# A change to a kernel

A Trainium2 kernel in Tile. Each change is traced through the code before it is run; then its result is given, and at the end why.

## The inputs

From the reference program:

~~~python
kernel_name = 'mk_adaln_ffn_d2_seqx_r8_5d5998'
~~~

The reference program's inputs, by name, type and shape:

~~~text
x: float32 [64, 32, 512]
itok_B_8_3872: int32 [64]
itok_B_2_6: int32 [64]
L0_cond_log_dt: float32 [32]
L0_cond_C: float32 [32, 64, 2]
L0_cond_log_A_real: float32 [32, 64]
L0_cond_A_imag: float32 [32, 64]
L0_cond_D: float32 [32]
L0_ffn_weight: float32 [512, 512]
L0_ffn_lora_A: float32 [8, 512, 16]
L0_ffn_lora_B: float32 [8, 16, 512]
L0_ffn_gw1: float32 [32, 512]
L0_ffn_gb1: float32 [32]
L0_ffn_ln_gamma: float32 [32]
L0_ffn_ln_beta: float32 [32]
L0_ffn_gw2: float32 [8, 32]
L0_ffn_gb2: float32 [8]
L1_cond_W_gate: float32 [1376, 512]
L1_cond_W_up: float32 [1376, 512]
L1_cond_W_down: float32 [512, 1376]
L1_cond_A_gate: float32 [1, 16, 16, 512]
L1_cond_B_gate: float32 [1, 16, 1376, 16]
L1_cond_A_up: float32 [1, 16, 16, 512]
L1_cond_B_up: float32 [1, 16, 1376, 16]
L1_cond_A_down: float32 [1, 16, 16, 1376]
L1_cond_B_down: float32 [1, 16, 512, 16]
L1_ffn_gate_w: float32 [16, 512]
L1_ffn_w_gate_up: float32 [16, 256, 512]
L1_ffn_w_down: float32 [16, 512, 128]
L1_ffn_shared_w_gate_up: float32 [1024, 512]
L1_ffn_shared_w_down: float32 [512, 512]
~~~

## The kernel

This version passes the check below. Parts that the changes do not touch are left out, as marked.

~~~python
from contextlib import ExitStack
import numpy as np
import concourse.bass as bass
import concourse.tile as tile
from concourse import mybir
from concourse._compat import with_exitstack
F32 = mybir.dt.float32
I32 = mybir.dt.int32
AF = mybir.ActivationFunctionType
ALU = mybir.AluOpType
AX = mybir.AxisListType
PSUM = bass.MemoryType.PSUM
DRAM = bass.MemoryType.DRAM
P = 128
B, H, L = 64, 32, 512
NS = 64
TB, NTB = 512, 4
HB = TB // B
NC = L // P
NT = B * H // P
E0, R0, G0 = 8, 16, 32
CAP = int(3.0 * B * H / E0)
F, NF = 1376, 11
E1 = 16
NS1 = 4
NTE = 47
NA, NB = 16, 32
NQ = NA + NB
KW = 640
SLOT = 1536
GB = 8
NG, TG = B // GB, GB * H
HG = GB // 2
RK = 16
TW = HG * RK // 2
DW = L // 2 + 2 * TW
FP = NF * P
NJ = (NF + 1) // 2
NQ_A = NC + NJ
AW = 2 * RK * NQ_A
TWO_PI_HI = 6.28125
TWO_PI_LO = 2.0 * np.pi - 6.28125
LN2_HI = 0.693145751953125
LN2_LO = np.log(2.0) - 0.693145751953125
MAGIC = 12582912.0
EDGE = 3.1415925
C_ID, C_ONE, C_POS, C_L, C_R = 0, 128, 256, 304, 308
C_SGN, C_B1, C_B2, C_IOTA = 310, 311, 315, 319
C_OWN = 335
C_HALF = 339
NCONST = 355
D_UP, D_COL, D_TOK = 0, 128, 256
NDISP = 272
def _constants():
# ... lines 55 to 70 left out
    for at, phase in ((C_B1, p < NS), (C_B2, p >= NS)):
# ... lines 72 to 82 left out
    d[:, D_TOK : D_TOK + NT] = b // HG * P + h * HG + b % HG
    return c, d
@with_exitstack
def kernel_body(ctx: ExitStack, tc: tile.TileContext, a: dict, out: bass.AP):
    nc = tc.nc
    mm, tt, ts = nc.tensor.matmul, nc.vector.tensor_tensor, nc.vector.tensor_scalar
    stt, red = nc.vector.scalar_tensor_tensor, nc.vector.tensor_reduce
    const = ctx.enter_context(tc.tile_pool(name="const", bufs=1))
    keep = ctx.enter_context(tc.tile_pool(name="keep", bufs=1, side="right"))
    dram = ctx.enter_context(tc.tile_pool(name="dram", bufs=1, space=DRAM))
    ps_mm = ctx.enter_context(tc.tile_pool(name="ps_mm", bufs=2, space=PSUM))
    ps_td = ctx.enter_context(tc.tile_pool(name="ps_td", bufs=2, space=PSUM))
    ps_acc = ctx.enter_context(tc.tile_pool(name="ps_acc", bufs=4, space=PSUM))
    def bank(pool, name):
        return pool.tile([P, TB], F32, tag="bank", name=name)
    def over(x, n):
        return x.unsqueeze(2).to_broadcast([x.shape[0], x.shape[1], n])
    def rows(x, n):
        return x.unsqueeze(1).to_broadcast([x.shape[0], n, x.shape[1]])
    cst = const.tile([P, NCONST], F32, name="cst")
    s4 = const.tile([P, 5, H], F32, name="s4")
    nc.sync.dma_start(s4, a["s4"])
    nc.sync.dma_start(cst, a["cst"])
    dsk = const.tile([1, H], F32, name="dsk")
    nc.gpsimd.dma_start(dsk, a["dskip"])
    ints = const.tile([P, 2, B], I32, name="ints")
    nc.gpsimd.dma_start(ints[:, 0, :], a["length"].partition_broadcast(P))
    nc.gpsimd.dma_start(ints[:, 1, :], a["lora_idx"].partition_broadcast(P))
    row0 = const.tile([P, 3 * G0 + E0], F32, name="row0")
    nc.gpsimd.dma_start(row0, a["row0"].partition_broadcast(P))
    gw2 = const.tile([G0, E0], F32, name="gw2")
    nc.gpsimd.dma_start(gw2, a["gw2"])
    ag = const.tile([P, NC, G0 + P], F32, name="ag")
    nc.gpsimd.dma_start(ag, a["ag"])
    gw = const.tile([P, NC, E1], F32, name="gw")
    nc.gpsimd.dma_start(gw, a["gw"])
    ident = cst[:, C_ID : C_ID + P]
    ones = cst[:, C_ONE : C_ONE + P]
    def col(i):
        return cst[:, i : i + 1]
    def top2(v, oh, best, low, pool):
        t, n = v.shape[1], v.shape[2]
        iota = rows(cst[:, C_IOTA : C_IOTA + n], t)
        at = pool.tile([P, t], F32, tag="top_at", name="top_at")
        cand = pool.tile([P, t, n], F32, tag="top_cand", name="top_cand")
        rest = pool.tile([P, t, n], F32, tag="top_rest", name="top_rest")
# ... lines 129 to 137 left out
    xall = keep.tile([P, NC, H, B], F32, name="xall")
# ... lines 139 to 143 left out
    wl0 = first.enter_context(tc.tile_pool(name="wl0", bufs=1))
    w0 = wl0.tile([P, NC + 1, L], F32, name="w0")
    nc.sync.dma_start(w0, a["w0"])
    kpad = dram.tile([H, KW], F32, name="kpad")
    with tc.tile_pool(name="kgen", bufs=1, side="right") as kg:
        def small(name, n=H):
            return kg.tile([P, n], F32, name=name)
        def exp_parts(x, n, name):
            k, r, m = small(f"k_{name}", n), small(f"r_{name}", n), small(f"m_{name}", n)
            s = kg.tile([P, n], I32, name=f"s_{name}")
# ... lines 154 to 187 left out
        th = kg.tile([P, H, NQ], F32, name="th")
        kk = kg.tile([P, H, NQ], F32, name="kk")
        dec = kg.tile([P, H, NQ], F32, name="dec")
        sn1 = kg.tile([P, H, NQ], F32, name="sn1")
        sn2 = kg.tile([P, H, NA], F32, name="sn2")
        th3, k3, sn3 = (kg.tile([P, 2, H], F32, name=x) for x in ("th3", "k3", "sn3"))
# ... lines 194 to 197 left out
        HH = H // 2
        def angles(hs):
            tt(th[:, hs, :], over(im[:, hs], NQ), rows(pos, HH), ALU.mult)
            sine(sn1[:, hs, :], th[:, hs, :], kk[:, hs, :], C_B1)
            sine(sn2[:, hs, :], th[:, hs, 0:NA], kk[:, hs, 0:NA], C_B2)
            tt(sn1[:, hs, NA:NQ], sn1[:, hs, NA:NQ], dec[:, hs, NA:NQ], ALU.mult)
# ... lines 204 to 223 left out
        tt(t0, t0, t1, ALU.add)
        nc.vector.reciprocal(rden, t0)
        ts(rden, rden, 2.0, None, ALU.mult)
        p_re, q_im = small("p_re"), small("q_im")
# ... lines 228 to 236 left out
        zero = kg.tile([H, P - 1], F32, name="zero")
        nc.vector.memset(zero, 0.0)
        nc.gpsimd.dma_start(kpad[:, 0 : P - 1], zero)
        ksb = kg.tile([P, H, NB], F32, name="ksb")
        def kernels(g):
# ... lines 242 to 246 left out
            product = tt(wk, wk, dec[:, hs, 0:NA], ALU.mult)
            kp = bank(ps_mm, f"kp_{g}")
            for i in range(HH):
                mm(kp[:NA, i * NB : (i + 1) * NB], wk[:, i, :], sn1[:, g * HH + i, NA:NQ], start=True, stop=True)
            nc.vector.tensor_copy(ksb[:NA, hs, :], kp[:NA, :].rearrange("a (h b) -> a h b", b=NB))
            done = tt(ksb[0:1, hs, 0], ksb[0:1, hs, 0], dsk[:, hs], ALU.add)
            nc.gpsimd.dma_start(
                kpad[hs, P - 1 : P - 1 + L].rearrange("h (a b) -> a h b", b=NB), ksb[:NA, hs, :]
            )
            return product, done
        product, _ = kernels(0)
        with tc.issue_after(product.ins):
            angles(slice(HH, H))
        _, done = kernels(1)
    cond = ExitStack()
    wcond = cond.enter_context(tc.tile_pool(name="wcond", bufs=1, side="right"))
    lora = cond.enter_context(tc.tile_pool(name="lora", bufs=2, side="right"))
    wc = wcond.tile([P, NF, 2 * L], F32, name="wc")
    wn = wcond.tile([P, NF, 2, DW], F32, name="wn")
    intf = const.tile([P, 2, B], F32, name="intf")
    mlen = const.tile([P, NC, B], F32, name="mlen")
    row_a, row_b = const.tile([P, B], I32, name="row_a"), const.tile([P, 2, NG], I32, name="row_b")
    own = const.tile([P, 2, NG], I32, name="own")
    rows_f = const.tile([P, B + 2 * NG], F32, name="rows_f")
    nc.gpsimd.dma_start(own, a["lora_own"])
    with tc.issue_after(done.ins):
        nc.vector.tensor_copy(intf, ints)
        for j in range(NC):
            ts(mlen[:, j, :], intf[:, 0, :], col(C_L + j), None, ALU.is_gt)
    def table_rows():
        ts(rows_f[:, 0:B], intf[:, 1, :], float(P), col(C_L), ALU.mult, ALU.add)
        nc.vector.tensor_copy(row_a, rows_f[:, 0:B])
        nc.vector.tensor_copy(rows_f[:, B:], own.rearrange("p k g -> p (k g)"))
        ts(rows_f[:, B:], rows_f[:, B:], float(RK), col(C_R), ALU.mult, ALU.add)
        nc.vector.tensor_copy(row_b.rearrange("p k g -> p (k g)"), rows_f[:, B:])
    def adapters(g):
        wa = lora.tile([P, GB, AW], F32, tag="wa", name=f"wa_{g}", bufs=1)
        for b in range(GB):
            at = bass.IndirectOffsetOnAxis(ap=row_a[:, g * GB + b : g * GB + b + 1], axis=0)
            last = nc.gpsimd.indirect_dma_start(wa[:, b, :], None, a[f"la{b // HG}"], at)
        wb = lora.tile([P, 2 * FP], F32, tag="wb", name=f"wb_{g}")
        wd = lora.tile([P, L], F32, tag="wd", name=f"wd_{g}")
        with tc.issue_after(last.ins):
            for which in range(2):
                at = bass.IndirectOffsetOnAxis(ap=row_b[:, which, g : g + 1], axis=0)
                nc.gpsimd.indirect_dma_start(wb[:, which * FP : (which + 1) * FP], None, a[f"lb{which}"], at)
            at = bass.IndirectOffsetOnAxis(ap=row_b[:, 0, g : g + 1], axis=0)
            nc.gpsimd.indirect_dma_start(wd, None, a["ld"], at)
        return wa.rearrange("p b (i q) -> p b i q", q=NQ_A), wb, wd
    x1d = dram.tile([NTB, P, NC, TB], F32, name="x1d")
    with tc.tile_pool(name="l0", bufs=1) as l0, tc.tile_pool(name="l0b", bufs=2) as l0b:
        hg = l0.tile([P, NT, G0], F32, name="hg")
        tmp = [l0.tile([P, 4, P], F32, name=f"tmp_{tb}") for tb in range(NTB)]
        for tb in range(NTB):
            yT = l0b.tile([P, NC, TB], F32, tag="yT", name=f"yT_{tb}")
            for hl in range(HB):
                h = tb * HB + hl
                if h % 2 == 0:
                    g = l0b.tile([P, 2, L], F32, tag="g", name=f"g_{h}", bufs=3)
                    load = nc.sync.dma_start(
                        g, bass.AP(tensor=kpad.tensor, offset=kpad.offset + h * KW, ap=[[1, P], [KW, 2], [1, L]])
                    )
                    if 4 <= h // 2 < 4 + NF:
                        j = h // 2 - 4
                        with tc.issue_after(load.ins):
                            nc.sync.dma_start(wc[:, j, :], a["cw"][j])
                            nc.sync.dma_start(wn[:, j, :, TW : TW + L // 2], a["cn"][j])
                y = bank(ps_mm, f"y_{h}")
                cols = slice(hl * B, (hl + 1) * B)
                for d in range(NC):
                    mm(
                        y[:, d * B : NC * B],
                        g[:, h % 2, d * P : (d + 1) * P],
# ... lines 320 to 324 left out
            if tb == 1:
                with tc.issue_after(kept.ins):
                    table_rows()
                got = [adapters(0)]
            for i in range(4):
                n = tb * 4 + i
                gt = bank(ps_td, f"gt_{n}")
                for c in range(NC):
                    mm(
                        gt[:, 0 : G0 + P],
                        yT[:, c, i * P : (i + 1) * P],
# ... lines 336 to 339 left out
                tt(hg[:, n, :], gt[:, 0:G0], row0[:, 0:G0], ALU.add)
                nc.scalar.copy(tmp[tb][:, i, :], gt[:, G0 : G0 + P])
            for o in range(NC):
                ps = bank(ps_acc, f"main_{tb}_{o}")
                for c in range(NC):
                    mm(
                        ps,
                        w0[:, c, o * P : (o + 1) * P],
# ... lines 348 to 352 left out
        mu, var, rstd, nw = (l0.tile([P, NT], F32, name=x) for x in ("mu", "var", "rstd", "nw"))
        sq = l0b.tile([P, TB], F32, tag="tw", name="sq").rearrange("p (n g) -> p n g", g=G0)
# ... lines 355 to 360 left out
        nc.scalar.activation(rstd, var, AF.Sqrt)
        nc.vector.reciprocal(rstd, rstd)
        tt(nw, rstd, rstd, ALU.mult)
        tt(nw, nw, var, ALU.mult)
# ... lines 365 to 369 left out
        ts(hg, hg, 0.0, None, ALU.max)
        gp = bank(ps_mm, "gates")
        for tb in range(NTB):
            tr = bank(ps_td, f"hgT_{tb}")
            for i in range(4):
                nc.tensor.transpose(tr[:G0, i * P : (i + 1) * P], hg[:, tb * 4 + i, :], ident)
            hT = l0b.tile([P, TB], F32, tag="tw", name=f"hT_{tb}")
            nc.vector.tensor_copy(hT[:G0], tr[:G0, :])
            for i in range(4):
                n = tb * 4 + i
                mm(gp[:, n * E0 : (n + 1) * E0], hT[:G0, i * P : (i + 1) * P], gw2, start=True, stop=True)
        gates = l0.tile([P, NT, E0], F32, name="gates_sb")
        tt(gates, gp[:, 0 : NT * E0].rearrange("p (n e) -> p n e", e=E0), rows(row0[:, 3 * G0 :], NT), ALU.add)
        oh, best = l0.tile([P, 2, NT, E0], F32, name="oh0"), l0.tile([P, 2, NT], F32, name="best0")
        top2(gates, oh, best, -1e30, l0)
        sg = l0.tile([P, 2, NT], F32, name="sg0")
        tt(sg[:, 1, :], best[:, 1, :], best[:, 0, :], ALU.subtract)
        nc.scalar.activation(sg[:, 1, :], sg[:, 1, :], AF.Exp)
        ts(sg[:, 0, :], sg[:, 1, :], 1.0, None, ALU.add)
        nc.vector.reciprocal(sg[:, 0, :], sg[:, 0, :])
        tt(sg[:, 1, :], sg[:, 1, :], sg[:, 0, :], ALU.mult)
        cn = bank(ps_mm, "counts")
        for n in range(NT):
            mm(cn[:, 0 : 2 * E0], ones, oh[:, :, n, :], start=(n == 0), stop=(n == NT - 1))
        allowed = l0.tile([P, 2, E0], F32, name="allowed")
        ts(
# ... lines 396 to 405 left out
        wgt = l0.tile([P, NT * E0], F32, name="wgt")
        tt(wgt, oh[:, 0, :, :].rearrange("p n e -> p (n e)"), oh[:, 1, :, :].rearrange("p n e -> p (n e)"), ALU.add)
        for tb in range(NTB):
            flat = tmp[tb].rearrange("p i (e r) -> p (i e) r", r=R0)
            tt(flat, flat, over(wgt[:, tb * 4 * E0 : (tb + 1) * 4 * E0], R0), ALU.mult)
            tr = bank(ps_td, f"tmpT_{tb}")
            for i in range(4):
                nc.tensor.transpose(tr[:, i * P : (i + 1) * P], tmp[tb][:, i, :], ident)
            tw = l0b.tile([P, TB], F32, tag="tw", name=f"tw_{tb}")
            nc.scalar.copy(tw, tr)
            for o in range(NC):
                ps = bank(ps_acc, f"lora_{tb}_{o}")
                mm(ps, w0[:, NC, o * P : (o + 1) * P], tw, start=True, stop=True)
                tt(xT[tb][:, o, :], xT[tb][:, o, :], ps, ALU.add)
            nc.gpsimd.dma_start(x1d[tb], xT[tb])
    first.close()
    zd = dram.tile([NT * P, L], F32, name="zd")
    yd = dram.tile([NTE * P, L], F32, name="yd")
    wshared = ctx.enter_context(tc.tile_pool(name="wshared", bufs=1))
    sw = [wshared.tile([P, SLOT], F32, name=f"sw_{j}") for j in range(NS1)]
    for j in range(NS1):
        nc.sync.dma_start(sw[j], a["sw"][j])
    glu = ctx.enter_context(tc.tile_pool(name="glu", bufs=2))
    rt = ctx.enter_context(tc.tile_pool(name="rt", bufs=1))
    disp = rt.tile([P, NDISP], F32, name="disp")
    nc.gpsimd.dma_start(disp, a["disp"])
    lg = rt.tile([P, NT, E1], F32, name="lg")
    oh = rt.tile([P, 2, NT, E1], F32, name="oh")
    best, shr = rt.tile([P, 2, NT], F32, name="best"), rt.tile([P, 2, NT], F32, name="shr")
    mx, sm = rt.tile([P, NT], F32, name="mx"), rt.tile([P, NT], F32, name="sm")
    both = rt.tile([P, NT, E1], F32, name="both")
    posi = rt.tile([P, 2, NT], I32, name="posi")
    tok = rt.tile([P, NTE + 1], I32, name="tok")
    of_tile = rt.tile([1, NTE + 1], I32, name="of_tile")
    zT = xT
    NE = NT * E1
    def logits(q):
        lp = bank(ps_td, f"lp_{q}")
        for c in range(NC):
            mine = xall[:, c, :, q * 16 : (q + 1) * 16]
            mm(lp[:E1, :], gw[:, c, :], mine, start=(c == 0), stop=(c == NC - 1))
        lt = glu.tile([P, TB], F32, tag="si", name=f"lt_{q}")[:E1, :]
        nc.scalar.copy(lt, lp[:E1, :])
        return lt
    def by_tokens(q, lt):
        lp = bank(ps_td, f"lpt_{q}")
        for n in range(NTB):
            nc.tensor.transpose(lp[:, n * E1 : (n + 1) * E1], lt[:, n * P : (n + 1) * P], ident[:E1, :E1])
        to = lg[:, q * NTB : (q + 1) * NTB, :]
        nc.vector.tensor_copy(to, lp[:, 0 : NTB * E1].rearrange("p (n e) -> p n e", e=E1))
    def chosen(q):
        ns = slice(q * NTB, (q + 1) * NTB)
# ... lines 458 to 461 left out
        red(sm[:, ns], x, AX.X, ALU.add)
        nc.vector.reciprocal(sm[:, ns], sm[:, ns])
        tt(x, x, over(sm[:, ns], E1), ALU.mult)
        top2(x, o, b, -2.0, rt)
        tt(sm[:, ns], b[:, 0, :], b[:, 1, :], ALU.add)
        nc.vector.reciprocal(sm[:, ns], sm[:, ns])
        tt(shr[:, :, ns], b, rows(sm[:, ns], 2), ALU.mult)
        tt(both[:, ns, :], o[:, 0, :, :], o[:, 1, :, :], ALU.add)
    def gate_up(ps, tb, j, which, cs=range(NC), bs=slice(0, B)):
        to = ps.rearrange("p (h b) -> p h b", b=B)[:, :, bs]
        for c in cs:
            i = which * L + c * P
            mine = xall[:, c, tb * HB : (tb + 1) * HB, bs]
            mm(to, sw[j][:, i : i + P], mine, start=(c == 0), stop=(c == NC - 1))
    by_hand = {mybir.EngineType.PE, mybir.EngineType.DVE, mybir.EngineType.Activation}
    ordered, l1s = ExitStack(), ExitStack()
    ordered.enter_context(tc.manual_schedule(engines=by_hand))
    l1 = l1s.enter_context(tc.tile_pool(name="l1c", bufs=2))
    rdm = [l1.tile([P, GB * RK], F32, name=f"rdm_{half}", bufs=1) for half in range(2)]
    for half in range(2):
        nc.vector.memset(rdm[half], 0.0)
    def columns(g, j):
        lo = j // NJ * RK
        src = got[g][0][:, :, lo : lo + RK, NC + j % NJ].rearrange("p (h s b) r -> p s h b r", h=2, s=2)
        for half in range(2):
            at = half * (TW + L // 2)
            to = wn[:, j, :, at : at + TW].rearrange("p s (b r) -> p s b r", r=RK)
            nc.vector.tensor_copy(to, src[:, :, half])
    def batches(g, c, half=None):
        lo, n = (g * GB, GB) if half is None else (g * GB + half * HG, HG)
        return xall[:, c, :, lo : lo + n]
    def gathered_down(g):
        wr = l1.tile([P, 2, NC, P], F32, tag="wr", name=f"wr_{g}", bufs=1)
        for half in range(2):
            src = got[g][0][:, half * HG : (half + 1) * HG, :, 0:NC].rearrange("p b i c -> p c b i")
            nc.scalar.copy(wr[:, half].rearrange("p c (b i) -> p c b i", b=HG), src)
        return wr
    def ranks(g, wr):
        ps = bank(ps_td, f"r_{g}")
        for half in range(2):
            for c in range(NC):
                mm(
                    ps[:, half * P : (half + 1) * P],
                    wr[:, half, c, :],
# ... lines 506 to 509 left out
        r = l1.tile([P, 2, TG], F32, tag="r", name=f"rs_{g}")
# ... lines 511 to 519 left out
    def features(half):
        return slice(TW, DW - TW) if half == 0 else slice(0, L // 2)
    class Group:
        def __init__(self, g):
            self.g = g
            self.zp = [[bank(ps_acc, f"zp_{g}_{half}_{s}") for s in range(2)] for half in range(2)]
        def down(self, j, at):
            for half in range(2):
                lo = half * TW
                for s in range(2):
                    mm(
                        self.zp[half][s][:, 0 : DW - TW],
                        at[:, half, :],
                        wn[:, j, s, lo : lo + DW - TW],
                        start=(j == 0),
                        stop=(j == NF - 1),
                    )
        def own(self):
# ... lines 538 to 547 left out
            self.zt = [l1.tile([P, L], F32, tag="zt", name=f"zt_{self.g}_{half}", bufs=3) for half in range(2)]
# ... lines 549 to 552 left out
        def turn_own(self):
            ps = bank(ps_td, f"rdt_{self.g}")
            for half in range(2):
                nc.tensor.transpose(ps[:, half * P : (half + 1) * P], rdm[half], ident)
            self.rd = l1.tile([P, 2 * P], F32, tag="rd", name=f"rd_{self.g}")
            nc.scalar.copy(self.rd, ps[:, 0 : 2 * P])
        def adapt(self):
            for half in range(2):
                zl = bank(ps_td, f"zl_{self.g}_{half}")
                mm(zl, self.rd[:, half * P : (half + 1) * P], got[self.g][2], start=True, stop=True)
                zt = self.zt[half]
                tt(zt, zt, zl, ALU.add)
                n = self.g * 2 + half
                nc.sync.dma_start(zd[n * P : (n + 1) * P, :], zt)
        def turn(self):
            for half in range(2):
                ps = bank(ps_td, f"ztp_{self.g}_{half}")
                for c in range(NC):
                    nc.tensor.transpose(ps[:, c * P : (c + 1) * P], self.zt[half][:, c * P : (c + 1) * P], ident)
                lo = self.g * GB + half * HG
                copy = (nc.vector.tensor_copy, nc.scalar.copy)[half]
                copy(xall[:, :, :, lo : lo + HG], ps.rearrange("p (c h b) -> p c h b", c=NC, b=HG))
    for j in range(NF):
        columns(0, j)
    r = ranks(0, gathered_down(0))
    past = None
    for g in range(NG):
        wa, wb, wd = got[g]
        this = Group(g)
        before = None
        for j in range(NF):
            ps = bank(ps_mm, f"gu_{g}_{j}")
            for which in range(2):
                half = ps[:, which * TG : (which + 1) * TG]
                for c in range(NC):
                    i = which * L + c * P
                    mm(half, wc[:, j, i : i + P], batches(g, c), start=(c == 0), stop=False)
                if which == 0 and j == 0 and past is not None:
                    past.turn_own()
                i = which * FP + j * P
                mm(half, wb[:, i : i + P], r[:, which, :], start=False, stop=True)
            si = glu.tile([P, TB], F32, tag="si", name=f"si_{g}_{j}")[:, 0:TG]
            nc.scalar.activation(si, ps[:, 0:TG], AF.Silu)
            at = glu.tile([P, TB], F32, tag="at", name=f"at_{g}_{j}")[:, 0:TG]
            at = at.rearrange("p (k t) -> p k t", k=2)
            tt(
                at.rearrange("p k (h b) -> p h k b", b=HG),
                si.rearrange("p (h k b) -> p h k b", k=2, b=HG),
                ps[:, TG : 2 * TG].rearrange("p (h k b) -> p h k b", k=2, b=HG),
                ALU.mult,
            )
            if past is not None:
                if j == 0:
                    past.adapt()
# ... lines 607 to 611 left out
            if j == 2 and g + 1 < NG:
                got.append(adapters(g + 1))
            if before is not None:
                this.down(j - 1, before)
            before = at
# ... lines 617 to 632 left out
        past = this
    acc, pools, wall, places = [], [], [], []
    wide = ExitStack()
    def shared(tb, behind=None, midway=None, hooks=None, first=None):
        op = []
        hooks = hooks or {}
        def done(*step):
            if step in hooks:
                hooks[step]()
        def down(j, at):
            if j == 0:
                op.extend(bank(ps_acc, f"op_{tb}_{o}") for o in range(NC))
            for o in range(NC):
                i = 2 * L + o * P
                mm(op[o], sw[j][:, i : i + P], at, start=(j == 0), stop=(j == NS1 - 1))
            done("down", j)
        before = None
        for j in range(NS1):
            if j == 0 and first is not None:
                pair = first()
            else:
                banks = ps_mm if hooks else (ps_mm, ps_td)[j % 2]
                pair = []
                for which in range(2):
                    pair.append(bank(banks, f"sgu_{tb}_{j}_{which}"))
                    gate_up(pair[-1], tb, j, which)
                    if which == 0:
                        done("gate", j)
            si = glu.tile([P, TB], F32, tag="si", name=f"ssi_{tb}_{j}")
            nc.scalar.activation(si, pair[0], AF.Silu)
            at = glu.tile([P, TB], F32, tag="at", name=f"sat_{tb}_{j}")
            product = tt(at, si, pair[1], ALU.mult)
            if j == 0:
                x1 = pools[tb // 2].tile([P, NC, TB], F32, tag="acc", name=f"x1_{tb}")
                nc.sync.dma_start(x1, x1d[tb])
                acc.append(x1)
            done("up", j)
            if behind is not None:
                with tc.issue_after(product.ins):
                    behind(j)
            if before is not None:
                down(j - 1, before)
            before = at
            if j == 1 and midway is not None:
                midway()
        down(NS1 - 1, before)
        for o in range(NC):
            tt(x1[:, o, :], x1[:, o, :], op[o], ALU.add)
    def begun():
        pair = [bank(ps_mm, f"sgu_0_0_{which}") for which in range(2)]
        there, last = slice(0, B - 16), slice(B - 16, B)
        gate_up(pair[0], 0, 0, 0, bs=there)
# ... lines 685 to 689 left out
        past.adapt()
        cond.close()
        wbig = wide.enter_context(tc.tile_pool(name="wbig", bufs=1, side="right"))
        wall.append(wbig.tile([P, E1, SLOT], F32, name="wall"))
        for e in range(E1):
            nc.sync.dma_start(wall[0][:, e, :], a["xw"][e])
        gate_up(pair[1], 0, 0, 1, range(3, NC), there)
        past.turn()
        l1s.close()
        pools.append(ctx.enter_context(tc.tile_pool(name="early", bufs=2)))
        lt = logits(NG // 2 - 1)
        gate_up(pair[0], 0, 0, 0, bs=last)
        gate_up(pair[1], 0, 0, 1, bs=last)
        by_tokens(NG // 2 - 1, lt)
        return pair
    routing = ExitStack()
    def summed(x, n, step):
        pad, s, k = n // 2 * step, 1, 0
        while s < n:
            d = s * step
            tt(x[:, 1 - k, pad:], x[:, k, pad:], x[:, k, pad - d : pad + n * step - d], ALU.add)
            s, k = 2 * s, 1 - k
        return x[:, k, pad:]
    class Places:
        def __init__(self):
            rw = routing.enter_context(tc.tile_pool(name="rtw", bufs=1))
            self.rb = routing.enter_context(tc.tile_pool(name="rtb", bufs=2))
            self.cum = rw.tile([P, 2, NE // 2 + NE], F32, name="cum")
            self.tot, self.place = rw.tile([P, NE], F32, name="tot"), rw.tile([P, NT, E1], F32, name="place")
            self.cut = rw.tile([P, 2, E1 // 2 + E1], F32, name="cut")
            self.ntl, self.base = rw.tile([P, E1], F32, name="ntl"), rw.tile([P, E1], F32, name="base")
            self.pos, self.til, self.off = (rw.tile([P, 2, NT], F32, name=x) for x in ("pos", "til", "off"))
            self.owner = rw.tile([1, NTE + 1], F32, name="owner")
            nc.vector.memset(self.cum[:, :, 0 : NE // 2], 0.0)
            nc.vector.memset(self.cut[:, :, 0 : E1 // 2], 0.0)
            self.made = []
        def counts(self):
            flat = both.rearrange("p n e -> p (n e)")
            ahead, total = bank(ps_td, "ahead"), bank(ps_td, "total")
            mm(total[:, 0:NE], ones, flat, start=True, stop=True)
            mm(ahead[:, 0:NE], disp[:, D_UP : D_UP + P], flat, start=True, stop=True)
            cum, cut, ntl, base, place = self.cum, self.cut, self.ntl, self.base, self.place
            nc.vector.tensor_copy(self.tot, total[:, 0:NE])
            nc.vector.tensor_copy(cum[:, 0, NE // 2 :], total[:, 0:NE])
            upto = summed(cum, NT, E1)
            ts(ntl, upto[:, NE - E1 :], 1.0 / P, (P - 1.0) / P - 0.5 + 0.5 / P, ALU.mult, ALU.add)
            ts(ntl, ntl, MAGIC, MAGIC, ALU.add, ALU.subtract)
            nc.vector.tensor_copy(cut[:, 0, E1 // 2 :], ntl)
            self.ends = summed(cut, E1, 1)
            tt(base, self.ends, ntl, ALU.subtract)
            ts(base, base, float(P), None, ALU.mult)
            pf = place.rearrange("p n e -> p (n e)")
            tt(pf, upto, self.tot, ALU.subtract)
            tt(pf, pf, ahead[:, 0:NE], ALU.add)
            tt(place, place, rows(base, NT), ALU.add)
        def positions(self):
            pos, til, off, place = self.pos, self.til, self.off, self.place
            for k in range(2):
                tt(oh[:, k, :, :], oh[:, k, :, :], place, ALU.mult)
                red(pos[:, k, :], oh[:, k, :, :], AX.X, ALU.add)
            nc.vector.tensor_copy(posi, pos)
            ts(til, pos, 1.0 / P, -0.5 + 0.5 / P, ALU.mult, ALU.add)
            ts(til, til, MAGIC, MAGIC, ALU.add, ALU.subtract)
            stt(off, til, -float(P), pos, ALU.mult, ALU.add)
        def owners(self):
            past = self.cum[0:1].rearrange("p k n -> p (k n)").rearrange("p (t e) -> p t e", e=E1)
            at = disp[0:1, D_COL : D_COL + NTE + 1]
            tt(past, over(at, E1), rows(self.ends[0:1, :], NTE + 1), ALU.is_ge)
            red(self.owner, past, AX.X, ALU.add)
            ts(self.owner, self.owner, E1 - 1.0, None, ALU.min)
            nc.vector.tensor_copy(of_tile, self.owner)
        def one_hot(self, i):
            k, ns = i % 2, slice(i // 2 * 4, i // 2 * 4 + 4)
            at_row = self.rb.tile([P, 4, P], F32, tag="at_row", name=f"at_row_{i}")
            at = disp[:, D_COL : D_COL + P]
            tt(at_row, rows(at, 4), over(self.off[:, k, ns], P), ALU.is_equal)
            in_tile = self.rb.tile([P, 4, NTE + 1], F32, tag="in_tile", name=f"in_tile_{i}")
            tt(in_tile, rows(at[:, 0 : NTE + 1], 4), over(self.til[:, k, ns], NTE + 1), ALU.is_equal)
            ids = disp[:, D_TOK + i // 2 * 4 : D_TOK + i // 2 * 4 + 4]
            tt(in_tile, in_tile, over(ids, NTE + 1), ALU.mult)
            self.made.append((at_row, in_tile))
        def listed(self, i):
            if i == 0:
                self.held = bank(ps_td, "held")
            for n in range(4):
                at_row, in_tile = self.made[i]
                mm(
                    self.held[:, 0 : NTE + 1],
                    at_row[:, n, :],
                    in_tile[:, n, :],
                    start=(i == 0 and n == 0),
                    stop=(i == NQ_L - 1 and n == 3),
                )
            if i == NQ_L - 1:
                nc.vector.tensor_copy(tok, self.held[:, 0 : NTE + 1])
    NQ_L = 2 * NT // 4
    def begin_places():
        chosen(NG // 2 - 1)
        places.append(Places())
    def listing(i):
        def both_engines():
            if i < NQ_L:
                places[0].one_hot(i)
            if i > 0:
                places[0].listed(i - 1)
        return both_engines
    hooks = {
        ("up", 0): begin_places,
        ("down", 0): lambda: places[0].counts(),
        ("up", 2): lambda: (places[0].positions(), places[0].owners()),
        ("up", 3): listing(0),
    }
    shared(0, hooks=hooks, first=begun)
    steps = [("gate", 0), ("up", 0), ("gate", 1), ("up", 1), ("down", 0), ("gate", 2), ("up", 2), ("down", 1)]
    shared(1, hooks={s: listing(i + 1) for i, s in enumerate(steps)})
    routing.close()
    ordered.close()
    wflat = wall[0].rearrange("p e s -> p (e s)")
    with tc.tile_pool(name="ex", bufs=2) as ex:
        def gathered(t):
            zr = ex.tile([P, L], F32, tag="zr", name=f"zr_{t}", bufs=3)
            nc.gpsimd.indirect_dma_start(
                zr, None, zd[:, :], bass.IndirectOffsetOnAxis(ap=tok[:, t : t + 1], axis=0)
            )
            return zr
        def turned(t, zr):
            ps = bank(ps_td, f"zrp_{t}")
            for c in range(NC):
                nc.tensor.transpose(ps[:, c * P : (c + 1) * P], zr[:, c * P : (c + 1) * P], ident)
            x = ex.tile([P, NC, P], F32, tag="zx", name=f"zx_{t}")
            nc.scalar.copy(x.rearrange("p c t -> p (c t)"), ps)
            return x
        def gated(t, x):
            start = nc.tensor.snap(nc.tensor.value_load(of_tile[0:1, t : t + 1], min_val=0, max_val=E1 - 1) * SLOT)
            ps = bank(ps_mm, f"egu_{t}")
            for c in range(NC):
                mm(ps[:, 0:256], x[:, c, :], wflat[:, bass.ds(start + c * 256, 256)], start=(c == 0), stop=(c == NC - 1))
            si = ex.tile([P, P], F32, tag="esi", name=f"esi_{t}")
            nc.scalar.activation(si, ps[:, 0:P], AF.Silu)
            at = ex.tile([P, P], F32, tag="eat", name=f"eat_{t}")
            tt(at, si, ps[:, P : 2 * P], ALU.mult)
            return start, at
        def flipped(t, at):
            ps = bank(ps_acc, f"eap_{t}")
            nc.tensor.transpose(ps[:, 0:P], at, ident)
            x = ex.tile([P, P], F32, tag="eax", name=f"eax_{t}")
            nc.vector.tensor_copy(x, ps[:, 0:P])
            return x
        def lowered(t, start, x):
            ps = bank(ps_acc, f"ey_{t}")
            mm(ps, x, wflat[:, bass.ds(start + 1024, L)], start=True, stop=True)
            y = ex.tile([P, L], F32, tag="ey", name=f"eys_{t}")
            nc.vector.tensor_copy(y, ps)
            nc.sync.dma_start(yd[t * P : (t + 1) * P, :], y)
        x = turned(0, gathered(0))
        late = None
        for t in range(NTE):
            start, at = gated(t, x)
            if t + 1 < NTE:
                x = turned(t + 1, gathered(t + 1))
            if late is not None:
                lowered(*late)
            late = (t, start, flipped(t, at))
        lowered(*late)
    wide.close()
    pools.append(ctx.enter_context(tc.tile_pool(name="late_acc", bufs=2, side="right")))
    with tc.tile_pool(name="fin", bufs=NT) as fin:
        order = [q * NTB + tb for tb in range(NTB) for q in range(NTB)]
        pairs = []
        for n in order:
            g = [fin.tile([P, L], F32, tag=f"g{k}", name=f"g{k}_{n}", bufs=(NT, 4)[k]) for k in range(2)]
            for k in range(2):
                nc.gpsimd.indirect_dma_start(
                    g[k], None, yd[:, :], bass.IndirectOffsetOnAxis(ap=posi[:, k, n : n + 1], axis=0)
                )
            pairs.append(g)
        def weighed(lo, hi):
            for i in range(lo, hi):
                n, g = order[i], pairs[i]
                ts(g[0], g[0], shr[:, 0, n : n + 1], None, ALU.mult)
                stt(g[0], g[1], shr[:, 1, n : n + 1], g[0], ALU.mult, ALU.add)
        cuts = (0, 0, 4, 7, 10, 13, NT)
        shared(2, behind=lambda j: weighed(cuts[j], cuts[j + 1]))
        def routed():
            for tb in range(NTB):
                for o in range(NC):
                    ps = bank((ps_mm, ps_td)[o % 2], f"moe_{tb}_{o}")
                    by_head = ps.rearrange("p (h b) -> p h b", b=B)
                    for q in range(4):
                        src = pairs[tb * 4 + q][0][:, o * P : (o + 1) * P]
                        nc.tensor.transpose(by_head[:, :, q * 2 * GB : (q + 1) * 2 * GB], src, ident)
                    tt(acc[tb][:, o, :], acc[tb][:, o, :], ps, ALU.add)
                    if tb < NTB - 1:
                        nc.sync.dma_start(out[tb, :, o, :], acc[tb][:, o, :])
        shared(3, behind=lambda j: weighed(cuts[4 + j], cuts[5 + j]) if j < 2 else None, midway=routed)
        for o in range(NC):
            nc.sync.dma_start(out[3, :, o, :], acc[3][:, o, :])
def _layout(v):
    n = {k: np.asarray(x) for k, x in v.items()}
    def chunks(w, reverse=False):
        w = w.reshape(NC, P, -1)
        return (w[:, ::-1] if reverse else w).transpose(1, 0, 2)
    def reversed_cols(w):
        return w.reshape(w.shape[0], -1, P)[:, :, ::-1].reshape(w.shape)
    a = dict(zip(("cst", "disp"), _constants(), strict=True))
    x = n["x"].reshape(B, NTB, HB, NC, P)[..., ::-1]
    a["xT"] = x.transpose(1, 4, 3, 2, 0).reshape(NTB, P, NC, TB)
# ... lines 897 to 912 left out
    def padded(w):
        return np.concatenate([w, np.zeros((NF * P - F, w.shape[1]), w.dtype)]).reshape(NF, P, -1)
    cw = []
    for name in ("W_gate", "W_up"):
        w = padded(n[f"L1_cond_{name}"]).reshape(NF, P, NC, P)[..., ::-1]
        cw.append(w.transpose(0, 3, 2, 1).reshape(NF, P, L))
    a["cw"] = np.concatenate(cw, 2)
    a["cn"] = padded(n["L1_cond_W_down"].T).reshape(NF, P, 2, L // 2)
    def by_row(w, nk):
        return w.reshape(E1, RK, nk, P).transpose(0, 3, 1, 2)
    la = [by_row(n[f"L1_cond_{x}"][0].reshape(E1, RK, NC, P)[..., ::-1], NC) for x in ("A_gate", "A_up")]
    wide = ((0, 0), (0, 0), (0, FP - F))
    dn = by_row(np.pad(n["L1_cond_A_down"][0], wide), NF)
    dn = np.concatenate([dn, np.zeros_like(dn[..., :1])], 3)
    for half in range(2):
        t = [np.concatenate([la[half ^ k], dn[..., k * NJ : (k + 1) * NJ]], 3) for k in range(2)]
        a[f"la{half}"] = np.concatenate(t, 2).reshape(E1 * P, AW)
    for which, x in enumerate(("B_gate", "B_up")):
        a[f"lb{which}"] = np.pad(n[f"L1_cond_{x}"][0].transpose(0, 2, 1), wide).reshape(E1 * RK, FP)
    a["ld"] = n["L1_cond_B_down"][0].transpose(0, 2, 1).reshape(E1 * RK, L)
    def whole(gu, dn):
        return gu.reshape(2, P, NC, P), reversed_cols(dn.T)
    sgu = n["L1_ffn_shared_w_gate_up"].reshape(2, NC, P, L)
    sdn = n["L1_ffn_shared_w_down"]
    sw = []
    for s in range(NS1):
        gu, dn = whole(sgu[:, s], sdn[:, s * P : (s + 1) * P])
        sw.append(np.concatenate([gu.transpose(3, 0, 2, 1).reshape(P, 2 * L), dn], 1))
# ... lines 941 to 948 left out
def kernel(**inputs):
# ... lines 950 to 953 left out
    for name, x in _layout(inputs).items():
        arrays[f"in_{name}"] = x
        aps[name] = nc.dram_tensor(f"in_{name}", x.shape, mybir.dt.from_np(x.dtype), kind="ExternalInput").ap()
    out = nc.dram_tensor("out", (NTB, P, NC, TB), F32, kind="ExternalOutput").ap()
# ... lines 958 to 963 left out
~~~

## The check

Each version is built for the chip and then run in the instruction-level simulator with its race detector on. The run must end, and the outputs must be finite and agree with the reference within bounds. A version can fail by a data race, a semaphore race, a deadlock, NaN or inf, wrong values, a read of memory that it has not written, or a refusal by the build. The simulator fills memory that was never written with NaN and refuses most reads of bytes that still belong to an earlier tile. Tile gives a tile its slot at its first write; tiles of one tag take their slots in the order in which the code first writes them, while other ready work may be reordered; a deadlock over slots is found when the kernel is built. The race detector takes semaphore waits and drains, with what follows from them, as order. Queue order serves between TensorE's matmuls and transposes, except in the row-tile case below; on another engine it does not order a compute instruction's write after an earlier compute instruction's read, whatever the distance. It also counts as data races, when nothing orders them, two engines on one PSUM bank and 32-partition quadrant, reads included; two matmuls from different row tiles of one tiling mode into one bank and quadrant; and two Pool instructions in which different Q7 cores both read or both write the same 16 partitions, the cores being counted from each operand's start partition. A wait on an engine's compute instruction covers its earlier compute instructions. Most reads of SBUF or PSUM bytes last written under another tensor's name are refused, padding included.

## Change 1, to the kernel above

~~~diff
--- before.py
+++ after.py
@@ -24,6 +24,7 @@
 E1 = 16
 NS1 = 4
 NTE = 47
+NTU = 42
 NA, NB = 16, 32
 NQ = NA + NB
 KW = 640
@@ -294,8 +295,13 @@
             nc.gpsimd.indirect_dma_start(wd, None, a["ld"], at)
         return wa.rearrange("p b (i q) -> p b i q", q=NQ_A), wb, wd
     x1d = dram.tile([NTB, P, NC, TB], F32, name="x1d")
+    yd = dram.tile([NTE * P, L], F32, name="yd")
     with tc.tile_pool(name="l0", bufs=1) as l0, tc.tile_pool(name="l0b", bufs=2) as l0b:
         hg = l0.tile([P, NT, G0], F32, name="hg")
+        none = l0.tile([P, L], F32, name="none")
+        nc.gpsimd.memset(none, 0.0)
+        for t in range(NTU, NTE):
+            nc.gpsimd.dma_start(yd[t * P : (t + 1) * P, :], none)
         tmp = [l0.tile([P, 4, P], F32, name=f"tmp_{tb}") for tb in range(NTB)]
         for tb in range(NTB):
             yT = l0b.tile([P, NC, TB], F32, tag="yT", name=f"yT_{tb}")
@@ -420,7 +426,6 @@
             nc.gpsimd.dma_start(x1d[tb], xT[tb])
     first.close()
     zd = dram.tile([NT * P, L], F32, name="zd")
-    yd = dram.tile([NTE * P, L], F32, name="yd")
     wshared = ctx.enter_context(tc.tile_pool(name="wshared", bufs=1))
     sw = [wshared.tile([P, SLOT], F32, name=f"sw_{j}") for j in range(NS1)]
     for j in range(NS1):
@@ -658,6 +663,7 @@
                     gate_up(pair[-1], tb, j, which)
                     if which == 0:
                         done("gate", j)
+            done("products", j)
             si = glu.tile([P, TB], F32, tag="si", name=f"ssi_{tb}_{j}")
             nc.scalar.activation(si, pair[0], AF.Silu)
             at = glu.tile([P, TB], F32, tag="at", name=f"sat_{tb}_{j}")
@@ -758,6 +764,7 @@
             red(self.owner, past, AX.X, ALU.add)
             ts(self.owner, self.owner, E1 - 1.0, None, ALU.min)
             nc.vector.tensor_copy(of_tile, self.owner)
+            nc.vector.tensor_copy(of_tile[:, NTE : NTE + 1], self.ends[0:1, E1 - 1 : E1])
         def one_hot(self, i):
             k, ns = i % 2, slice(i // 2 * 4, i // 2 * 4 + 4)
             at_row = self.rb.tile([P, 4, P], F32, tag="at_row", name=f"at_row_{i}")
@@ -793,6 +800,62 @@
             if i > 0:
                 places[0].listed(i - 1)
         return both_engines
+    def gathered(t):
+        zr = pool_of[0].tile([P, L], F32, tag="zr", name=f"zr_{t}", bufs=3)
+        nc.gpsimd.indirect_dma_start(
+            zr, None, zd[:, :], bass.IndirectOffsetOnAxis(ap=tok[:, t : t + 1], axis=0)
+        )
+        return zr
+    def turned(t, zr):
+        ps = bank(ps_td, f"zrp_{t}")
+        for c in range(NC):
+            nc.tensor.transpose(ps[:, c * P : (c + 1) * P], zr[:, c * P : (c + 1) * P], ident)
+        x = pool_of[0].tile([P, NC, P], F32, tag="zx", name=f"zx_{t}")
+        nc.scalar.copy(x.rearrange("p c t -> p (c t)"), ps)
+        return x
+    def gated(t, x):
+        start = nc.tensor.snap(nc.tensor.value_load(of_tile[0:1, t : t + 1], min_val=0, max_val=E1 - 1) * SLOT)
+        ps = bank(ps_mm, f"egu_{t}")
+        for c in range(NC):
+            mm(ps[:, 0:256], x[:, c, :], wall[0].rearrange("p e s -> p (e s)")[:, bass.ds(start + c * 256, 256)], start=(c == 0), stop=(c == NC - 1))
+        si = pool_of[0].tile([P, P], F32, tag="esi", name=f"esi_{t}")
+        nc.scalar.activation(si, ps[:, 0:P], AF.Silu)
+        at = pool_of[0].tile([P, P], F32, tag="eat", name=f"eat_{t}")
+        tt(at, si, ps[:, P : 2 * P], ALU.mult)
+        return start, at
+    def flipped(t, at):
+        ps = bank(acc_of[0], f"eap_{t}")
+        nc.tensor.transpose(ps[:, 0:P], at, ident)
+        x = pool_of[0].tile([P, P], F32, tag="eax", name=f"eax_{t}")
+        nc.vector.tensor_copy(x, ps[:, 0:P])
+        return x
+    def lowered(t, start, x):
+        ps = bank(acc_of[0], f"ey_{t}")
+        mm(ps, x, wall[0].rearrange("p e s -> p (e s)")[:, bass.ds(start + 1024, L)], start=True, stop=True)
+        y = pool_of[0].tile([P, L], F32, tag="ey", name=f"eys_{t}")
+        nc.vector.tensor_copy(y, ps)
+        nc.sync.dma_start(yd[t * P : (t + 1) * P, :], y)
+    def worked(lo, hi, x=None):
+        x = turned(lo, gathered(lo)) if x is None else x
+        late = None
+        for t in range(lo, hi):
+            start, at = gated(t, x)
+            if t + 1 < hi:
+                x = turned(t + 1, gathered(t + 1))
+            if late is not None:
+                lowered(*late)
+            late = (t, start, flipped(t, at))
+        lowered(*late)
+    experts, pool_of, ahead, acc_of = ExitStack(), [], [], [ps_acc]
+    def more():
+        routing.close()
+        pool_of.append(experts.enter_context(tc.tile_pool(name="ex", bufs=2)))
+        ahead.append(turned(0, gathered(0)))
+        used = nc.values_load(of_tile[0:1, NTE : NTE + 1], min_val=0, max_val=NTE)
+        acc_of[0] = ps_td
+        with tc.If(used > NTU):
+            worked(NTU, NTE)
+        acc_of[0] = ps_acc
     hooks = {
         ("up", 0): begin_places,
         ("down", 0): lambda: places[0].counts(),
@@ -801,56 +864,10 @@
     }
     shared(0, hooks=hooks, first=begun)
     steps = [("gate", 0), ("up", 0), ("gate", 1), ("up", 1), ("down", 0), ("gate", 2), ("up", 2), ("down", 1)]
-    shared(1, hooks={s: listing(i + 1) for i, s in enumerate(steps)})
-    routing.close()
+    shared(1, hooks={("products", NS1 - 1): more} | {s: listing(i + 1) for i, s in enumerate(steps)})
     ordered.close()
-    wflat = wall[0].rearrange("p e s -> p (e s)")
-    with tc.tile_pool(name="ex", bufs=2) as ex:
-        def gathered(t):
-            zr = ex.tile([P, L], F32, tag="zr", name=f"zr_{t}", bufs=3)
-            nc.gpsimd.indirect_dma_start(
-                zr, None, zd[:, :], bass.IndirectOffsetOnAxis(ap=tok[:, t : t + 1], axis=0)
-            )
-            return zr
-        def turned(t, zr):
-            ps = bank(ps_td, f"zrp_{t}")
-            for c in range(NC):
-                nc.tensor.transpose(ps[:, c * P : (c + 1) * P], zr[:, c * P : (c + 1) * P], ident)
-            x = ex.tile([P, NC, P], F32, tag="zx", name=f"zx_{t}")
-            nc.scalar.copy(x.rearrange("p c t -> p (c t)"), ps)
-            return x
-        def gated(t, x):
-            start = nc.tensor.snap(nc.tensor.value_load(of_tile[0:1, t : t + 1], min_val=0, max_val=E1 - 1) * SLOT)
-            ps = bank(ps_mm, f"egu_{t}")
-            for c in range(NC):
-                mm(ps[:, 0:256], x[:, c, :], wflat[:, bass.ds(start + c * 256, 256)], start=(c == 0), stop=(c == NC - 1))
-            si = ex.tile([P, P], F32, tag="esi", name=f"esi_{t}")
-            nc.scalar.activation(si, ps[:, 0:P], AF.Silu)
-            at = ex.tile([P, P], F32, tag="eat", name=f"eat_{t}")
-            tt(at, si, ps[:, P : 2 * P], ALU.mult)
-            return start, at
-        def flipped(t, at):
-            ps = bank(ps_acc, f"eap_{t}")
-            nc.tensor.transpose(ps[:, 0:P], at, ident)
-            x = ex.tile([P, P], F32, tag="eax", name=f"eax_{t}")
-            nc.vector.tensor_copy(x, ps[:, 0:P])
-            return x
-        def lowered(t, start, x):
-            ps = bank(ps_acc, f"ey_{t}")
-            mm(ps, x, wflat[:, bass.ds(start + 1024, L)], start=True, stop=True)
-            y = ex.tile([P, L], F32, tag="ey", name=f"eys_{t}")
-            nc.vector.tensor_copy(y, ps)
-            nc.sync.dma_start(yd[t * P : (t + 1) * P, :], y)
-        x = turned(0, gathered(0))
-        late = None
-        for t in range(NTE):
-            start, at = gated(t, x)
-            if t + 1 < NTE:
-                x = turned(t + 1, gathered(t + 1))
-            if late is not None:
-                lowered(*late)
-            late = (t, start, flipped(t, at))
-        lowered(*late)
+    worked(0, NTU, ahead[0])
+    experts.close()
     wide.close()
     pools.append(ctx.enter_context(tc.tile_pool(name="late_acc", bufs=2, side="right")))
     with tc.tile_pool(name="fin", bufs=NT) as fin:
~~~

### Trace

1. The hunks in order.
 - `NTU = 42` is added beside `NTE = 47`.
 - DRAM `yd` moves above pool `l0`. A new `none` tile of [128, 512] F32 (2 KiB a partition) is zeroed on Pool and sent to `yd` tiles 42 to 46.
 - The old `yd` line goes.
 - `shared` gains `done("products", j)` between the gate/up matmuls and the Silu.
 - `owners` writes `of_tile[:, 47]` from `self.ends`.
 - The expert helpers move above `shared(0)`. They take their pool from `pool_of` and the banks for `eap`/`ey` from `acc_of`; `gated` keeps `ps_mm`.
 - `worked` and `more` are new. `more` closes `routing`, opens `ex`, makes `zx_0`, loads `used`, and runs tiles 42 to 46 under `tc.If(used > NTU)`.
 - `shared(1)` gets the hook `("products", 3)`. After `ordered.close()` comes `worked(0, NTU, ahead[0])`.

2. The `yd` fill. `nc.gpsimd.memset(none, 0.0)` covers 128 partitions by 512 columns, and each fill moves 128 rows: t=42 gives rows 5376 to 5503, t=44 gives 5632 to 5759, t=46 gives 5888 to 6015. `yd` has 47*128 = 6016 rows, so the last trip ends exactly at its edge. The memset is the producer of all the bytes that are read, and the later writes in the If hit the same tensor under the same name, which is tracked as WAW. Pool writes SBUF only, so the operand is legal. Does every row of `yd` have a writer when the If is not taken? Rows 0 to 5375 come from `worked(0, NTU, ...)` and the rest from these fills. That closes the question.

3. The count in `of_tile`. The tile is [1, 48] I32. The old copy `nc.vector.tensor_copy(of_tile, self.owner)` writes all 48, and then column 47 is overwritten with `self.ends[0:1, 15:16]`. `summed(cut, E1, 1)` returns the inclusive prefix sum, so entry 15 is the total tile count. Both copies are DVE writes that Tile orders. `value_load` in `gated` uses columns 0 to 46 only, so the owner in column 47 is not missed. `used` has max 47, which matches 4096 assignments (32 tiles) plus at most 15 more tiles from partial filling. The cast goes to I32, as for the owners. This new operand is sound.

4. When does the hook fire, and is `tok` ready? In `shared(1)` the steps map as ("gate",0)->listing(1), ("up",0)->2, ("gate",1)->3, ("up",1)->4, ("down",0)->5, ("gate",2)->6, ("up",2)->7, ("down",1)->8. `down(1)` is called in trip j=2, after its product. With `NQ_L = 2 * 16 // 4 = 8`, listing(8) calls `listed(7)`, which copies `held` into `tok`. The hook at ("products", 3) is in trip j=3, so `tok` is written and `held` has been read. `routing.close()` there follows the last `made` use, so `ex` opening in that space meets only released tiles.

5. PSUM held at the hook. Pools: `ps_mm` 2, `ps_td` 2, `ps_acc` 4, eight banks in all.
 - `ps_acc`: `op_1_0` to `op_1_3` opened in `down(0)` during trip j=1 and stay open until the adds after `down(3)`. All four are held, which is why `acc_of[0] = ps_td` is set before the If.
 - `ps_td`: `held` is finished; `zrp_0` is written by transposes and drained by `nc.scalar.copy`. Both slots are obtainable.
 - `ps_mm`: `hooks` is a non-empty dict in `shared(1)`, so `banks = ps_mm if hooks else ...` selects `ps_mm` for every j. In trip j=3 the pair is `sgu_1_3_0` and `sgu_1_3_1`, which takes both slots.

6. Who frees the pair? Its readers are `nc.scalar.activation(si, pair[0], AF.Silu)` and `tt(at, si, pair[1], ALU.mult)`. In the changed text these lines stand after `done("products", j)`. So when `more` runs, both `ps_mm` banks are written and still unread.

7. Does anything in `more` need a `ps_mm` slot? `turned(0, gathered(0))` takes only `ps_td`. Inside the If, `worked(42, 47)` begins with `turned(42, ...)`, again on `ps_td`, and then `gated(42, x)`: `ps = bank(ps_mm, f"egu_{t}")` followed by a matmul into it. That matmul is the first write of `egu_42`, and it needs a slot of a pool of two, both belonging to the `sgu_1_3` pair. `acc_of` does not redirect this bank.

8. Could the Silu and the product run ahead of the If? The region lies inside `tc.manual_schedule(engines=by_hand)` with PE, DVE and Activation; `ordered.close()` comes only after `shared(1)`. On these three engines the code order therefore holds. The If body holds instructions of all three (matmul, `activation`, `tt`), and an If is scheduled as one discrete unit, so the Silu of trip 3 cannot be interleaved into it. The chain closes: `egu_42` waits for the release of a pair bank; the release waits for the Silu (bank 0) or the product (bank 1); both stand behind the If on Activation and DVE; the If contains `egu_42`. Whether the branch is taken at run time plays no part, since slots are assigned when the kernel is built.

9. Other slots in the If, briefly. `zx_0` is held across it, leaving one of two `zx` slots; `zx_43` is written after `gated(42)` has read `zx_42`, so a free slot exists. In `ps_td`, trip t=42 uses `zrp_43` then `eap_42`; t=43 uses `zrp_44`, `ey_42`, `eap_43`, each read before two more are needed. `zr` has three slots and `zr_0` is released by its transposes. None of these blocks.

10. The tail. `worked(0, 42, ahead[0])` runs after `shared(1)` ends, with `acc_of[0] = ps_acc`, and the `op_1` banks are drained by then. `experts.close()` precedes `wide.close()`, and `wall` outlives every reader. Nothing fails here.

11. Weighing. The fill, the count and the list are ordered by their tracked tiles. The one fault is certain on the forced order: two `ps_mm` banks are held by readers that come after an If which asks for a third. The forecast is a deadlock over PSUM slots, found when the kernel is built, before any value or race could show.

Verdict before the run: it deadlocks (chance of passing: 4 in 100).

### Result

The version deadlocked.

~~~text
DeadlockException: Deadlock detected!
Tile zx_42_4087 (needed by I-4077, BassTileConditionalBlock from kernel.py::856) is waiting for a slot of tag 'zx' of pool 'ex' (bufs=2); only 1 of that tag's slots is held (by zx_0_4061), but this control-flow block can't start until as many are free as its body uses.
If the tiles on a line above must be live at the same time, raise bufs= for their tag or give some of them another tag.
  line 975, in kernel: with tile.TileContext(nc) as tc:
~~~

## Trying a fix

The message says that block I-4077, the If that first needs zx_42, waits on tag 'zx' of pool 'ex', bufs=2, with one slot held by zx_0. In `more`, `ahead.append(turned(0, gathered(0)))` precedes the If, and zx_0 is read only by `worked(0, NTU, ahead[0])` after it. The body rotates five zx tiles through both slots, and the block starts only with as many free as it uses: two wanted, one free. Step 9 needed only one. The same slip stands at `done("products", j)`: both `ps_mm` banks of the trip-3 pair await a Silu and product placed behind the If. This repair has both tags free at the block. Making zx_0 after the If needs no extra SBUF, unlike a larger bufs; the hook moves behind the product.

~~~diff
--- before.py
+++ after.py
@@ -664,9 +664,9 @@
                     if which == 0:
                         done("gate", j)
-            done("products", j)
             si = glu.tile([P, TB], F32, tag="si", name=f"ssi_{tb}_{j}")
             nc.scalar.activation(si, pair[0], AF.Silu)
             at = glu.tile([P, TB], F32, tag="at", name=f"sat_{tb}_{j}")
             product = tt(at, si, pair[1], ALU.mult)
+            done("products", j)
             if j == 0:
                 x1 = pools[tb // 2].tile([P, NC, TB], F32, tag="acc", name=f"x1_{tb}")
@@ -851,5 +851,4 @@
         routing.close()
         pool_of.append(experts.enter_context(tc.tile_pool(name="ex", bufs=2)))
-        ahead.append(turned(0, gathered(0)))
         used = nc.values_load(of_tile[0:1, NTE : NTE + 1], min_val=0, max_val=NTE)
         acc_of[0] = ps_td
@@ -857,4 +856,5 @@
             worked(NTU, NTE)
         acc_of[0] = ps_acc
+        ahead.append(turned(0, gathered(0)))
     hooks = {
         ("up", 0): begin_places,
~~~

At the If no tile of pool `ex` is live, the trip-3 pair has been read by Silu and product, and `held` has been copied out of `ps_td`. The four `op_1` banks stay in `ps_acc`, which the body does not use, and the live `at` tiles belong to `glu`. No pool grows. What remains is the body itself under the If: its indirect gathers, its register loads and the race detector over the path that the run takes. Those were hidden by the deadlock, but passing is likelier than not. Chance of passing: 77 in 100.

The patched version passed the check.

The run confirms that the build gets past its ordering and that the outputs agree; the patched version was not run on a chip. The patch cures the fault: no `ex` tile and no unread `ps_mm` pair is live at the If. It gives up making `zx_0` ahead of the block, and the Silu and product of trip 3 now precede it. The hook's move was not tested alone, and which way the branch went is not printed.

## Why change 1 failed

The rule, from the message, is that a conditional block needs the slots that its body uses for tiles made inside it free at entry; turn-by-turn reuse inside does not count. The `ps_mm` wait falls under the same rule, though that it alone would stop the build is likely, not run separately. Before the change the expert loop ran after `shared(1)` with no If, so `zx` slots simply alternated.

On a chip. The build stops while the instructions are being ordered, so no program exists and nothing reaches a chip.

The trace in hindsight. The outcome was reached by a different cause from the one reported: steps 5 to 8 rest on `ps_mm`, while the message names `zx`. Step 9 is false where it concludes "None of these blocks": the one free `zx` slot is too few at entry. Step 11 is false in "The one fault is certain", since `zx` is another, and its forecast of "a deadlock over PSUM slots" misses, as the reported slots belong to the SBUF pool `ex`. The `ps_mm` wait is a real second cycle by the code; the patched version lacks it, since the pair is read before the block. Step 8 had the premise that an If is one discrete unit, but step 9 did not count the slots that the block wants free at entry. The pass supports steps 2 to 4 and 10 on the fill, the count, the list and the tail.

To carry over. When code moves into a conditional block in Tile, count for each tag and bank pool the slots that the tiles first written in its body use against those free at entry, subtracting tiles made before the block and read after it.
